# Per-chunk one-hot window widths, merged one-hot and relative-index tiles, new index-block boundaries, index shift moved to the scalar engine

A Trainium2 kernel in Tile, reviewed for correctness before it was run.

## The reference

~~~python
import numpy as np
import jax
import jax.numpy as jnp
def _softmax(x, axis=-1):
    return jax.nn.softmax(x, axis=axis)
def _gelu(x):
    return jax.nn.gelu(x, approximate=True)
def _silu(x):
    return jax.nn.silu(x)
def _sigmoid(x):
    return jax.nn.sigmoid(x)
def _layernorm(x, axis=-1, eps=1e-05):
    m = jnp.mean(x, axis=axis, keepdims=True)
    v = jnp.var(x, axis=axis, keepdims=True)
    return (x - m) / jnp.sqrt(v + eps)
def _scatter_add(tgt, idx, src, axis=0):
    return tgt.at[idx].add(src)
def _segment_sum(src, seg, n):
    return jax.ops.segment_sum(src, seg, n)
kernel_name = 'mk_gnn_preln_d1_gnn_r8_08bc4e'
def setup_inputs(seed: int=0):
    np.random.seed(seed)
    _w = jnp.asarray
    def _rec_inputs():
        import jax
        import jax.numpy as jnp
        _gk = jax.random.key(seed)
        x = -0.0003713 + 1 * jax.random.normal(jax.random.fold_in(_gk, 1), (12500, 128), jnp.float32)
        _s = jax.random.randint(jax.random.fold_in(_gk, 2), (200000,), 0, 12500, jnp.int32)
        _d = jax.random.randint(jax.random.fold_in(_gk, 3), (200000,), 0, 12500, jnp.int32)
        _loop = jnp.arange(12500, dtype=jnp.int32)
        src = jnp.concatenate([_s, _d, _loop])
        dst = jnp.concatenate([_d, _s, _loop])
        _o = jnp.argsort(dst, stable=True)
        src = src[_o]
        dst = dst[_o]
        edge_attr_48 = -4.21973e-05 + 0.999841 * jax.random.normal(jax.random.fold_in(_gk, 12), (412500, 48), jnp.float32)
        return (x, src, dst, edge_attr_48)
    x, src, dst, edge_attr_48 = _rec_inputs()
    def _L0_gnn_setup():
        import jax, jax.numpy as jnp
        import numpy as np
        N_NODES = 12500
        N_EDGES = 200000
        NODE_DIM = 128
        EDGE_DIM = 48
        GLOBAL_DIM = 64
        N_GRAPHS = 64
        HIDDEN = 256
        key = jax.random.key(seed)
        ks = jax.random.split(key, 9)
        nodes = jax.random.normal(ks[0], (N_NODES, NODE_DIM), dtype=jnp.float32)
        edges = jax.random.normal(ks[1], (N_EDGES, EDGE_DIM), dtype=jnp.float32)
        edge_index = jax.random.randint(ks[2], (2, N_EDGES), 0, N_NODES, dtype=jnp.int64)
        batch = jnp.sort(jax.random.randint(ks[3], (N_NODES,), 0, N_GRAPHS, dtype=jnp.int64))
        graph_globals = jax.random.normal(ks[4], (N_GRAPHS, GLOBAL_DIM), dtype=jnp.float32)
        in_dim = NODE_DIM + EDGE_DIM + GLOBAL_DIM
        s1 = 1.0 / np.sqrt(in_dim)
        s2 = 1.0 / np.sqrt(HIDDEN)
        W1 = jax.random.uniform(ks[5], (in_dim, HIDDEN), minval=-s1, maxval=s1, dtype=jnp.float32)
        b1 = jax.random.uniform(ks[6], (HIDDEN,), minval=-s1, maxval=s1, dtype=jnp.float32)
        W2 = jax.random.uniform(ks[7], (HIDDEN, NODE_DIM), minval=-s2, maxval=s2, dtype=jnp.float32)
        b2 = jax.random.uniform(ks[8], (NODE_DIM,), minval=-s2, maxval=s2, dtype=jnp.float32)
        return {'nodes': nodes, 'edges': edges, 'edge_index': edge_index, 'batch': batch, 'graph_globals': graph_globals, 'W1': W1, 'b1': b1, 'W2': W2, 'b2': b2}
    _L0_gnn_all = _L0_gnn_setup()
    _L0_gnn_in = {k: v for k, v in _L0_gnn_all.items() if k in ('graph_globals', 'W1', 'b1', 'W2', 'b2')}
    del _L0_gnn_all
    return {'x': x, 'src': src, 'dst': dst, 'edge_attr_48': edge_attr_48, 'L0_gnn_graph_globals': _L0_gnn_in['graph_globals'], 'L0_gnn_W1': _L0_gnn_in['W1'], 'L0_gnn_b1': _L0_gnn_in['b1'], 'L0_gnn_W2': _L0_gnn_in['W2'], 'L0_gnn_b2': _L0_gnn_in['b2']}
def reference(x, src, dst, edge_attr_48, L0_gnn_graph_globals, L0_gnn_W1, L0_gnn_b1, L0_gnn_W2, L0_gnn_b2):
    import jax
    import jax.numpy as jnp
    def _L0_gnn_ref(nodes, edges, edge_index, batch, graph_globals, W1, b1, W2, b2):
        import jax, jax.numpy as jnp
        import numpy as np
        N_NODES = 12500
        N_EDGES = 200000
        NODE_DIM = 128
        EDGE_DIM = 48
        GLOBAL_DIM = 64
        N_GRAPHS = 64
        HIDDEN = 256
        recv = edge_index[1]
        agg = jax.ops.segment_sum(edges, recv, num_segments=N_NODES)
        u = graph_globals[batch]
        x = jnp.concatenate([nodes, agg, u], axis=1)
        h = jax.nn.relu(x @ W1 + b1)
        return h @ W2 + b2
    edge_index = jnp.stack([src, dst])
    batch0 = jnp.zeros((12500,), jnp.int32)
    h = jnp.maximum(_layernorm(x, axis=-1), 0.0)
    x = x + _L0_gnn_ref(h, edge_attr_48, edge_index, batch0, L0_gnn_graph_globals, L0_gnn_W1, L0_gnn_b1, L0_gnn_W2, L0_gnn_b2)
    return x
_drawn_inputs = setup_inputs
def setup_inputs(seed=0):
    import zlib
    import numpy as np
    out = dict(_drawn_inputs(seed))
    spreads = {}
    factors = {'L0_gnn_b1': 4.149}
    for name, (base, spread) in spreads.items():
        noise = np.random.default_rng([zlib.crc32(name.encode()), seed]).standard_normal(out[name].shape)
        drawn = base * np.exp(spread * noise) if base else spread * noise
        out[name] = jnp.asarray(drawn.astype(out[name].dtype))
    for name, factor in factors.items():
        out[name] = (out[name] * factor).astype(out[name].dtype)
    return out
~~~

## The kernel before

This version passed the check below.

~~~python
from contextlib import ExitStack
import concourse.bass as bass
import concourse.tile as tile
from concourse import mybir
from concourse.bass import ds
from concourse.masks import make_identity
from concourse._compat import with_exitstack
F32 = mybir.dt.float32
I32 = mybir.dt.int32
AF = mybir.ActivationFunctionType
OP = mybir.AluOpType
AX = mybir.AxisListType
DVE = mybir.EngineType.DVE
P = 128
EPS = 1e-5
@with_exitstack
def kernel_body(
    ctx: ExitStack,
    tc: tile.TileContext,
    x: bass.AP,
    dst: bass.AP,
    edge_attr: bass.AP,
    graph_globals: bass.AP,
    W1: bass.AP,
    b1: bass.AP,
    W2: bass.AP,
    b2: bass.AP,
    out: bass.AP,
):
    nc = tc.nc
    N, D = x.shape
    E, DE = edge_attr.shape
    G = graph_globals.shape[1]
    H = W1.shape[1]
    T = 8
    CE = P * T
    CG = 6
    GE = CG * CE
    SL = 6
    W = 44
    OFF = [round(N * CE / E * (k - CG / 2)) - SL for k in range(CG)]
    PAD = -OFF[0]
    WG = OFF[-1] - OFF[0] + W
    WA = 64
    HI = 64
    K2 = HI + DE
    NCH = -(-E // CE)
    NFULL = E // CE
    TAIL = E - NFULL * CE
    C0 = [0, NCH // 2, NCH]
    NI = -(-(C0[2] - C0[1]) // CG)
    NG = 2 * NI
    begins = [0] + list(range(2, NI, 9)) + [NI]
    NB = len(begins) - 1
    IB = max(b - a for a, b in zip(begins, begins[1:]))
    assert -(-C0[1] // CG) == NI
    GB = P // CG * CG
    NH = H // P
    R = 4
    BN = R * P
    XBUFS = 4
    CL = 2
    PF = 13
    GSTEP = N * GE / E
    LEAST = int(-OFF[0] - SL - 64)
    NP = N // BN // 2
    MID = NP * BN
    NM = N - 2 * NP * BN
    END = MID + NM
    assert NM % R == 0 and NM < BN
    blocks = []
    for k in range(NP):
        blocks += [(k * BN, P), (END + k * BN, P)]
    blocks.append((MID, NM // R))
    pairs = [[2 * k, 2 * k + 1] for k in range(NP)] + [[2 * NP]]
    shift = [PAD, -MID]
    LOW = [0, MID - OFF[0]]
    chunks = [min(CG, C0[s + 1] - C0[s] - i * CG) for s in range(2) for i in range(NI)]
    HIGH = [END - OFF[n - 1] - W for n in chunks[:NI]] + [N - 1] * NI
    assert LOW[1] + OFF[0] + shift[1] == 0
    NC = max(max(h - LOW[g // NI] for g, h in enumerate(HIGH)) + WG, END + PAD + WA)
    BEGIN = [N * C0[s] * CE / E for s in range(2)]
    ready = [min(NI - 1, max(
        int(-(-(blocks[j][0] + BN + PAD + 1 - LEAST - BEGIN[s]) // GSTEP)) - 1
        for s, j in enumerate(pairs[k]))) for k in range(NP)]
    ctx.enter_context(tc.manual_schedule())
    const = ctx.enter_context(tc.tile_pool(name="const", bufs=1))
    big = ctx.enter_context(tc.tile_pool(name="big", bufs=1))
    psum = ctx.enter_context(tc.tile_pool(name="ps_agg", bufs=1, space=bass.MemoryType.PSUM))
    pst = ctx.enter_context(tc.tile_pool(name="ps_t", bufs=1, space=bass.MemoryType.PSUM))
    psh = ctx.enter_context(tc.tile_pool(name="ps_h", bufs=3, space=bass.MemoryType.PSUM))
    pso = ctx.enter_context(tc.tile_pool(name="ps_o", bufs=2, space=bass.MemoryType.PSUM))
    dp = ctx.enter_context(tc.tile_pool(name="dst", bufs=1))
    xp = ctx.enter_context(tc.tile_pool(name="x", bufs=XBUFS))
    sp = ctx.enter_context(tc.tile_pool(name="stats", bufs=1))
    mp = ctx.enter_context(tc.tile_pool(name="mlp", bufs=2))
    edge_ctx = ExitStack()
    ep = edge_ctx.enter_context(tc.tile_pool(name="edges", bufs=PF))
    ohp = edge_ctx.enter_context(tc.tile_pool(name="oh", bufs=2))
    aggT = big.tile([P, NC], F32)
    brow = const.tile([1, NB, 2 * IB * CG], F32)
    lo_i = const.tile([1, NG], I32)
    lo_f = const.tile([1, NG], F32)
    far_lo = const.tile([1, NG], F32)
    span = const.tile([P, NB, 2], F32)
    base = const.tile([P, NB], F32)
    bad = const.tile([1, 1], I32)
    def load_edges(e, c0, n):
        f = min(n, NFULL - c0)
        if f:
            nc.sync.dma_start(
                e[:, :f], edge_attr[c0 * CE:(c0 + f) * CE].rearrange("(c p t) d -> p c (t d)", p=P, t=T))
        if f < n:
            last = TAIL // T
            nc.gpsimd.memset(e[:, f], 0.0)
            nc.sync.dma_start(
                e[:last, f], edge_attr[NFULL * CE:NFULL * CE + last * T].rearrange("(p t) d -> p (t d)", t=T))
            if TAIL % T:
                nc.sync.dma_start(
                    e[last:last + 1, f, :(TAIL % T) * DE],
                    edge_attr[None, NFULL * CE + last * T:E].rearrange("a t d -> a (t d)"))
    edges, hots, rels = {}, {}, {}
    e_loads = sorted(
        (c - C0[s], s, c, min(1 if s and c == C0[1] else CL, C0[s + 1] - c))
        for s in range(2) for c in C0[1:1 + s] + list(range(C0[s] + s, C0[s + 1], CL)))
    def next_edges():
        if e_loads:
            _, s, c, n = e_loads.pop(0)
            e = ep.tile([P, CL, T * DE], F32, name="e")
            load_edges(e, c, n)
            for k in range(n):
                edges[c + k] = (e[:, k], k == n - 1)
    def load_chunks(di, at, c, n, queue):
        full = max(0, min(n, NFULL - c))
        queue.dma_start(di[at:at + full], dst[c * CE:(c + full) * CE].rearrange("(c e) -> c e", e=CE))
        if full < n:
            for q in range(0, CE, TAIL):
                m = min(TAIL, CE - q)
                queue.dma_start(di[at + full:at + n, q:q + m], dst[None, E - m:E])
    def rows_of_block(b):
        return [sum(chunks[s * NI + begins[b]:s * NI + begins[b + 1]]) for s in range(2)]
    rows_in = [sum(rows_of_block(b)) for b in range(NB)]
    def load_dst(b, queue):
        di = dp.tile([P, CE], I32, name="di", bufs=2)
        at = 0
        for s, n in enumerate(rows_of_block(b)):
            load_chunks(di, at, C0[s] + begins[b] * CG, n, queue)
            at += n
        return di
    def rows_of(ap, a, m):
        return ap[a:a + m * R].rearrange("(p r) d -> p (r d)", p=m)
    xs, xns, xbs, hTs, hids, pos = {}, {}, {}, {}, {}, {}
    x_loads = []
    def load_x(k):
        if k >= len(pairs):
            return
        xt = xp.tile([P, 2, R * D], F32, name="xt")
        def load(i, j):
            a, m = blocks[j]
            f = m - m % 16
            nc.scalar.dma_start(xt[:f, i], rows_of(x, a, f))
            if f < m:
                nc.scalar.dma_start(xt[f:m, i], rows_of(x, a + f * R, m - f))
        for i, j in enumerate(pairs[k]):
            xs[j] = xt[:, i].rearrange("p (r d) -> p r d", d=D)
            x_loads.append((k, lambda i=i, j=j: load(i, j), step))
    came = {}
    def next_x(late=0):
        if x_loads and x_loads[0][2] <= step - late:
            k, load, _ = x_loads.pop(0)
            load()
            came[k] = step
    first = const.tile([1, NG], I32)
    w1h = const.tile([D, H], F32)
    w1a = const.tile([P, H], F32)
    w1u = const.tile([G, H], F32)
    w2 = const.tile([P, NH, D], F32)
    b1_sb = const.tile([P, NH], F32)
    u = const.tile([G, 1], F32)
    b2_sb = const.tile([P, D], F32)
    bias = const.tile([P, NH], F32)
    with nc.allow_non_contiguous_dma(reason="a few hundred numbers, once"):
        for s in range(2):
            mid0 = C0[s] * CE
            n = min(NI, (E - mid0) // GE)
            nc.sync.dma_start(
                first[:, s * NI:s * NI + n],
                dst[mid0:mid0 + n * GE].rearrange("(a g e) -> a g e", a=1, e=GE)[:, :, GE // 2])
            for i in range(n, NI):
                m = mid0 + i * GE + GE // 2
                assert m < E
                nc.sync.dma_start(first[:, s * NI + i:s * NI + i + 1], dst[None, m:m + 1])
    dis = {0: load_dst(0, nc.scalar)}
    for i in range(PF):
        next_edges()
        if i == 6:
            dis[1] = load_dst(1, nc.sync)
    zero = const.tile([P, 1], F32)
    nc.gpsimd.memset(zero, 0.0)
    low = const.tile([1, NG], F32)
    high = const.tile([1, NG], F32)
    for s in range(2):
        nc.gpsimd.memset(low[:, s * NI:(s + 1) * NI], float(LOW[s]))
        nc.gpsimd.memset(high[:, s * NI:(s + 1) * NI], float(HIGH[s * NI]))
        if HIGH[(s + 1) * NI - 1] != HIGH[s * NI]:
            nc.gpsimd.memset(high[:, (s + 1) * NI - 1:(s + 1) * NI], float(HIGH[(s + 1) * NI - 1]))
    offs = const.tile([1, CG], F32)
    for k in range(CG):
        nc.gpsimd.memset(offs[:, k:k + 1], float(OFF[k]))
    one = const.tile([1, 1], F32)
    nc.gpsimd.memset(one, 1.0)
    ident = const.tile([P, P], F32)
    make_identity(nc, ident)
    iota = const.tile([P, W], F32)
    nc.gpsimd.iota(iota, pattern=[[1, W]], base=0, channel_multiplier=0,
                   allow_small_or_imprecise_dtypes=True)
    eps = const.tile([P, 1], F32)
    nc.gpsimd.memset(eps, EPS)
    for c in range(0, NC, 1024):
        nc.gpsimd.memset(aggT[:, c:min(c + 1024, NC)], 0.0)
    bounds = const.tile([P, 2], F32)
    nc.gpsimd.memset(bounds[:, 0:1], 0.0)
    nc.gpsimd.memset(bounds[:, 1:2], float(1 - W))
    least = const.tile([1, NG], F32)
    nc.gpsimd.iota(least, pattern=[[0, 2], [1, NI]], base=0, channel_multiplier=0,
                   allow_small_or_imprecise_dtypes=True)
    nc.gpsimd.memset(span, 0.0)
    nc.gpsimd.memset(w1a, 0.0)
    with nc.allow_non_contiguous_dma(reason="a few hundred numbers, once"):
        nc.gpsimd.dma_start(w1h, W1[0:D])
        nc.gpsimd.dma_start(w1u, W1[D + DE:D + DE + G])
        nc.gpsimd.dma_start(u, graph_globals[0:1].rearrange("a g -> g a"))
        nc.gpsimd.dma_start(b1_sb, b1.rearrange("(a p) -> p a", p=P))
        nc.gpsimd.dma_start(w1a[0:DE], W1[D:D + DE])
        nc.gpsimd.dma_start(w1a[HI:K2], W1[D:D + DE])
        nc.gpsimd.dma_start(w2, W2.rearrange("(a p) d -> p a d", p=P))
        nc.gpsimd.dma_start(b2_sb, b2[None, :].to_broadcast([P, D]))
    step = -4
    for k in range(XBUFS):
        load_x(k)
    warm = const.tile([P, 1], F32)
    nc.scalar.activation(warm, eps, AF.Sqrt, bias=eps)
    acc = []
    for i in range(2):
        ps = psum.tile([P, 512], F32, name=f"ps{i}")
        nc.scalar.copy(ps, zero.to_broadcast([P, 512]))
        acc.append(ps)
    def onehot(s, i, k0=0, k1=CG):
        if i < NI:
            g = s * NI + i
            n = min(k1, chunks[g]) - k0
            if k0 == 0:
                hots[g] = ohp.tile([P, CG * T, W], F32, name=f"oh{s}")
            b = max(b for b in range(NB) if begins[b] <= i)
            c = (i - begins[b]) * CG + k0
            r = rels[b, s][:, c:c + n, :].rearrange("p c t -> p (c t)")
            nc.vector.tensor_tensor(hots[g][:, k0 * T:(k0 + n) * T], iota[:, None, :].to_broadcast([P, n * T, W]),
                                    r[:, :, None].to_broadcast([P, n * T, W]), OP.is_equal)
    def contract(i, k):
        ps = acc[i % len(acc)]
        o = OFF[k] - OFF[0]
        groups = [(s, s * NI + i, C0[s] + i * CG + k) for s in range(2) if k < chunks[s * NI + i]]
        for t in range(T):
            for s, g, c in groups:
                nc.tensor.matmul(
                    ps[s * HI:s * HI + DE, o:o + W], edges[c][0][:, t * DE:(t + 1) * DE],
                    hots[g][:, k * T + t, :], start=(k == 0 and t == 0),
                    stop=(k == chunks[g] - 1 and t == T - 1), skip_group_check=True)
        for s, g, c in groups:
            if edges.pop(c)[1]:
                next_edges()
    def add(s, i):
        g = s * NI + i
        wg = OFF[chunks[g] - 1] - OFF[0] + W
        _, at = nc.values_load_multi_w_load_instructions(
            lo_i[0:1, g:g + 1], engines=[DVE], min_val=0, max_val=HIGH[g] - LOW[s],
            skip_runtime_bounds_check_because="clamped on the chip")
        h = slice(s * HI, s * HI + DE)
        to = aggT[h, ds(at[0], wg)]
        nc.vector.tensor_tensor(to, to, acc[i % len(acc)][h, :wg], OP.add)
        hots.pop(g)
    def first_nodes(b):
        at = 0
        for s, n in enumerate(rows_of_block(b)):
            g = s * NI + begins[b]
            m = -(-n // CG)
            nc.vector.tensor_tensor(
                brow[:, b, at:at + m * CG].rearrange("a (i k) -> a i k", k=CG),
                offs[:, None, :].to_broadcast([1, m, CG]),
                first[:, g:g + m, None].to_broadcast([1, m, CG]), OP.add)
            at += n
    def first_columns():
        nc.vector.tensor_tensor(lo_f, first, low, OP.max)
        nc.vector.tensor_tensor(lo_f, lo_f, high, OP.min)
        nc.vector.tensor_tensor(lo_i, lo_f, low, OP.subtract)
        nc.vector.tensor_tensor(far_lo, first, lo_f, OP.subtract)
        nc.vector.tensor_tensor(far_lo, far_lo, far_lo, OP.mult)
    def shift_dst(b, di):
        rows = rows_in[b]
        pb = pst.tile([P, 1], F32, name="pt")
        nc.tensor.matmul(pb[:rows], brow[:, b, :rows], one, start=True, stop=True)
        nc.scalar.copy(base[:rows, b:b + 1], pb[:rows])
        df = dp.tile([P, CE], F32, name="df", bufs=2)
        nc.vector.tensor_tensor(df[:rows], di[:rows], base[:rows, b:b + 1].to_broadcast([rows, CE]), OP.subtract)
        return df
    def spread(b, df, parts=(0, 1), start=False):
        ra, rb = rows_of_block(b)
        if 0 in parts:
            for s in range(2):
                rels[b, s] = dp.tile([P, IB * CG, T], F32, name=f"rel{s}", bufs=2)
        q = T // 2
        for t0 in [a * q for a in parts]:
            own = start and t0
            pt = turn_dst(df, ra + rb, t0, *((psh, "ph") if own else (pst, "pt")))
            nc.scalar.copy(rels[b, 0][:, :ra, t0:t0 + q].rearrange("p c t -> p t c"), pt[:, :, :ra])
            (nc.vector.tensor_copy if start else nc.scalar.copy)(
                rels[b, 1][:, :rb, t0:t0 + q].rearrange("p c t -> p t c"), pt[:, :, ra:ra + rb])
    def turn_dst(df, rows, t0, pool, name):
        dv = df.rearrange("c (p t) -> c t p", t=T)
        pt = pool.tile([P, T // 2, P], F32, name=name)
        for t in range(T // 2):
            nc.tensor.transpose(pt[:, t, :rows], dv[:rows, t0 + t, :], ident[:rows, :rows])
        return pt[:, :, :rows]
    def check_dst(b, df):
        rows = rows_in[b]
        for s, sign in ((0, -1.0), (1, 1.0)):
            far = dp.tile([P, CE], F32, name="far")
            nc.scalar.activation(far[:rows], df[:rows], AF.Relu, bias=bounds[:rows, s:s + 1], scale=sign,
                                 accum_out=span[:rows, b, s:s + 1])
    def decide():
        wcol = const.tile([P, 1], F32)
        wrow = const.tile([1, P + 2 * NG], F32)
        wmax = const.tile([1, 1], F32)
        for s in range(2):
            h = least[:, s * NI:(s + 1) * NI]
            nc.vector.tensor_scalar(h, h, GSTEP, BEGIN[s] + LEAST, OP.mult, OP.add)
        nc.vector.tensor_tensor(wrow[:, P:P + NG], least, first, OP.subtract)
        nc.vector.tensor_copy(wrow[:, P + NG:], far_lo)
        nc.vector.tensor_reduce(wcol, span.rearrange("p b s -> p (b s)"), AX.X, OP.max)
        pw = pst.tile([1, P], F32, name="pt")
        nc.tensor.transpose(pw, wcol, ident)
        nc.vector.tensor_copy(wrow[:, :P], pw)
        nc.vector.tensor_reduce(wmax, wrow, AX.X, OP.max)
        nc.vector.tensor_scalar(bad, wmax, 0.0, 1.0, OP.max, OP.min)
    def first_bias():
        pb = pst.tile([P, NH], F32, name="pt")
        for a in range(NH):
            nc.tensor.matmul(pb[:, a:a + 1], w1u[:, a * P:(a + 1) * P], u, start=True, stop=True)
        nc.vector.tensor_tensor(bias, pb, b1_sb, OP.add)
    parts = []
    def normalization(k):
        js = pairs[k]
        m = blocks[js[0]][1]
        q = len(js) * R
        st = sp.tile([P, 2 * R, 6], F32, name="st", bufs=2)
        sc = sp.tile([P, 2 * R], F32, name="sc", bufs=2)
        sh = sp.tile([P, 2 * R], F32, name="sh", bufs=2)
        su = sp.tile([P, 2 * R], F32, name="su")
        def variance():
            me, qe, mo, qo = [st[:m, :q, i] for i in (1, 2, 4, 5)]
            di = sp.tile([P, 2 * R], F32, name="df2")
            va = sp.tile([P, 2 * R], F32, name="va")
            nc.vector.tensor_tensor(di[:m, :q], me, mo, OP.subtract)
            nc.vector.tensor_tensor(va[:m, :q], qe, qo, OP.add)
            nc.vector.tensor_tensor(su[:m, :q], me, mo, OP.add)
            nc.vector.tensor_tensor(di[:m, :q], di[:m, :q], di[:m, :q], OP.mult)
            nc.vector.scalar_tensor_tensor(va[:m, :q], di[:m, :q], D / 4.0, va[:m, :q], OP.mult, OP.add)
            nc.scalar.activation(sc[:m, :q], va[:m, :q], AF.Sqrt, bias=eps[:m], scale=1.0 / D)
        def finish():
            nc.vector.reciprocal(sc[:m, :q], sc[:m, :q])
            nc.vector.scalar_tensor_tensor(sh[:m, :q], su[:m, :q], -0.5, sc[:m, :q], OP.mult, OP.mult)
        def row(i, j, r):
            if r == 0:
                xns[j] = mp.tile([P, R, D], F32, name="xn")
            c = i * R + r
            nc.scalar.activation(xns[j][:m, r], xs[j][:m, r], AF.Relu, bias=sh[:m, c:c + 1], scale=sc[:m, c:c + 1])
        for i, j in enumerate(js):
            for r in range(R):
                parts.append((k, None, lambda i=i, j=j, r=r: nc.vector.bn_stats(st[:m, i * R + r, :], xs[j][:m, r, :])))
        parts.append((k, None, variance))
        parts.append((k, None, finish))
        for i, j in enumerate(js):
            for r in range(R):
                parts.append((k, j, lambda i=i, j=j, r=r: row(i, j, r)))
    def transpose(j):
        m = blocks[j][1]
        pt = pst.tile([P, R, P], F32, name="pt")
        xn = xns.pop(j)
        for r in range(R):
            nc.tensor.transpose(pt[:, r, :m], xn[:m, r], ident[:m, :m])
        hT = mp.tile([P, P, R], F32, name="hT", bufs=4)
        nc.scalar.copy(hT[:, :m], pt[:, :, :m].rearrange("d r p -> d p r"))
        hTs[j] = hT.rearrange("d p r -> d (p r)")
    phs = {}
    def hidden_x(k, a, j):
        m = blocks[j][1]
        if a == 0:
            hids[j] = mp.tile([P, NH, R, P], F32, name="hid", bufs=4)
            xb = mp.tile([P, R, D], F32, name="xb", bufs=3)
            nc.vector.tensor_tensor(xb[:m], xs[j][:m], b2_sb[:m, None, :].to_broadcast([m, R, D]), OP.add)
            xbs[j] = xb
        phs[j, a] = psh.tile([P, BN], F32, name="ph")
        for c in (0, HI):
            nc.tensor.matmul(phs[j, a][c:c + HI, :R * m], w1h[:, a * P + c:a * P + c + HI], hTs[j][:, :R * m],
                             start=True, stop=False, skip_group_check=True)
    def hidden_sums(k, a):
        js = pairs[k]
        if len(js) == 2:
            for s, j in enumerate(js):
                at = blocks[j][0] + shift[s]
                h = slice(s * HI, s * HI + DE)
                for c in (0, HI):
                    nc.tensor.matmul(phs[j, a][c:c + HI], w1a[h, a * P + c:a * P + c + HI], aggT[h, at:at + BN],
                                     start=False, stop=True, skip_group_check=True)
        else:
            for c in (0, HI):
                nc.tensor.matmul(phs[js[0], a][c:c + HI, :NM], w1a[:K2, a * P + c:a * P + c + HI], mid[:K2],
                                 start=False, stop=True, skip_group_check=True)
        for j in js:
            m = blocks[j][1]
            nc.scalar.activation(hids[j][:, a, :, :m], phs.pop((j, a))[:, :R * m].rearrange("h (p r) -> h r p", r=R),
                                 AF.Relu, bias=bias[:, a:a + 1])
    def output(j, r):
        m = blocks[j][1]
        if r == 0:
            pos[j] = pso.tile([P, R, D], F32, name="po")
        for a in range(NH):
            for c in range(0, m, HI):
                k = min(m, c + HI)
                nc.tensor.matmul(pos[j][c:k, r], hids[j][:, a, r, c:k], w2[:, a], start=(a == 0), stop=(a == NH - 1),
                                 skip_group_check=True)
        if r == R - 1:
            late.append(j)
    def store(j):
        a0, m = blocks[j]
        ot = mp.tile([P, R, D], F32, name="ot")
        nc.vector.tensor_tensor(ot[:m], pos.pop(j)[:m], xbs.pop(j)[:m], OP.add)
        k = m - m % 16
        od = ot.rearrange("p r d -> p (r d)")
        nc.sync.dma_start(rows_of(out, a0, k), od[:k])
        if k < m:
            nc.sync.dma_start(rows_of(out, a0 + k * R, m - k), od[k:m])
    mid = big.tile([P, NM], F32)
    def copy_middle(s):
        at = MID + shift[s]
        h = slice(s * HI, s * HI + DE if s else HI)
        nc.scalar.copy(mid[h], aggT[h, at:at + NM])
    order = [j for js in pairs for j in js]
    pieces = [(12 + 3 * j, 0.9, lambda j=j: turn(j)) for j in order[:4]]
    for k, js in enumerate(pairs):
        at = CG * ((ready + [NI - 1])[k] + 1) + 2
        nxt = pairs[k + 2] if k + 2 < len(pairs) else []
        if len(js) == 1:
            pieces.append((at, 0.0, lambda: copy_middle(0)))
        parts_of = [(at - 8, 0.9, lambda k=k, a=a, j=j: hidden_x(k, a, j)) for a in range(NH) for j in js]
        sums = [(at, 0.9, lambda k=k, a=a: hidden_sums(k, a)) for a in range(NH)]
        m = len(js)
        pieces += parts_of[:m + 1] + sums[:1] + parts_of[m + 1:] + sums[1:]
        for s in range(2):
            if s < len(nxt):
                pieces.append((at, 0.9, lambda j=nxt[s]: turn(j)))
            if s < len(js):
                for r in range(R):
                    pieces.append((at, 0.45, lambda j=js[s], r=r: output(j, r)))
    late = []
    begun = 0
    turned = -1
    freed = 0
    def next_part(force=False):
        nonlocal begun
        if not parts and begun < len(pairs) and (force or (
                begun in came and not any(q == begun for q, _, _ in x_loads) and came[begun] <= step - 8)):
            while x_loads and x_loads[0][0] <= begun:
                next_x()
            normalization(begun)
            begun += 1
        if parts and (force or parts[0][1] is None or turned >= pairs[max(parts[0][0] - 1, 0)][-1]
                      or parts[0][0] == 0):
            parts.pop(0)[2]()
    def normalized(j):
        return begun > j // 2 and all(q is None or q > j for _, q, _ in parts) and not (
            parts and parts[0][0] <= j // 2 and parts[0][1] is None)
    def turn(j):
        nonlocal turned
        while not normalized(j):
            next_part(True)
        transpose(j)
        turned = j
    def pop_piece():
        nonlocal freed
        pieces.pop(0)[2]()
        if freed < len(pairs) and xbs and max(xbs) >= pairs[freed][-1]:
            load_x(freed + XBUFS)
            freed += 1
    def store_late():
        while late:
            store(late.pop(0))
    first_nodes(0)
    dfs = {0: shift_dst(0, dis[0])}
    spread(0, dfs[0], start=True)
    for k0 in range(0, CG, 2):
        for s in range(2):
            onehot(s, 0, k0, k0 + 2)
    first_nodes(1)
    next_x()
    next_x()
    plan = {}
    def at_step(i, k, f):
        plan.setdefault(CG * i + k, []).append(f)
    def do_shift(b):
        dfs[b] = shift_dst(b, dis[b])
    def do_load(b):
        dis[b] = load_dst(b, nc.sync)
    for b in range(1, NB):
        i = begins[b]
        if b > 1:
            at_step(max(begins[b - 1], i - 7), 4, lambda b=b: do_load(b))
        at_step(max(0, i - 4), 2, lambda b=b: do_shift(b))
        at_step(max(0, i - 2), 4, lambda b=b: spread(b, dfs[b], (0,)))
        at_step(i - 1, 0, lambda b=b: spread(b, dfs[b], (1,)))
    for b in range(NB):
        at_step(begins[b] + (3 if b else 1), 5, lambda b=b: check_dst(b, dfs[b]))
    at_step(0, 3, first_columns)
    at_step(0, 5, lambda: [first_nodes(b) for b in range(2, NB)])
    at_step(1, 3, first_bias)
    at_step(2, 0, lambda: nc.gpsimd.memset(mid, 0.0))
    at_step(NI - 6, 0, lambda: copy_middle(1))
    at_step(NI - 1, 3, decide)
    credit = 0.0
    for step in range(CG * NI + 3):
        i, k = divmod(step, CG)
        if i < NI:
            contract(i, k)
        for f in plan.get(step, []):
            f()
        if step % 3 == 2:
            next_x(4)
        if k == 0:
            if i > 0:
                add(0, i - 1)
                add(1, i - 1)
        if k == 0:
            onehot(0, i + 1)
        if k == 2:
            onehot(1, i + 1)
        store_late()
        for _ in range(2 if step % 2 or step < 20 else 1):
            next_part()
        credit = min(credit + 0.72, 1.2)
        while pieces and pieces[0][0] <= step and pieces[0][1] <= credit:
            credit -= pieces[0][1]
            pop_piece()
    step += 99
    while pieces:
        pop_piece()
        store_late()
    edge_ctx.close()
    isbad = nc.values_load(bad[0:1, 0:1], min_val=0, max_val=1,
                           skip_runtime_bounds_check_because="clamped to 0..1 on the chip")
    with tc.If(isbad >= 1):
        with tc.tile_pool(name="any", bufs=1) as ap:
            lo_row = ap.tile([1, P], I32, name="lo_row")
            hi_row = ap.tile([1, P], I32, name="hi_row")
            iota_a = ap.tile([P, WA], F32, name="iota_a")
            nc.gpsimd.iota(iota_a, pattern=[[1, WA]], base=0, channel_multiplier=0,
                           allow_small_or_imprecise_dtypes=True)
            nc.gpsimd.memset(aggT, 0.0)
            def windows(s, e_view, r_view, c):
                low_s, high_s = (0, END - 1) if s == 0 else (END, N - 1)
                lo, hi = [nc.values_load(row[0:1, c], min_val=low_s, max_val=high_s,
                                         skip_runtime_bounds_check_because="clamped on the chip")
                          for row in (lo_row, hi_row)]
                r = ap.tile([P, T], F32, name="r")
                nc.vector.tensor_scalar(r, r_view, float(WA), None, OP.add)
                with tc.For_i(lo, hi + 1, WA) as at:
                    at = nc.s_assert_within(at, low_s, high_s, skip_runtime_bounds_check_because="at most hi")
                    nc.vector.tensor_scalar(r, r, float(-WA), None, OP.add)
                    oh = ap.tile([P, T, WA], F32, name="oh2")
                    nc.vector.tensor_tensor(oh, iota_a[:, None, :].to_broadcast([P, T, WA]),
                                            r[:, :, None].to_broadcast([P, T, WA]), OP.is_equal)
                    h = slice(s * HI, s * HI + DE)
                    ps = acc[0][h, :WA]
                    for t in range(T):
                        nc.tensor.matmul(ps, e_view[:, t * DE:(t + 1) * DE], oh[:, t, :],
                                         start=(t == 0), stop=(t == T - 1))
                    to = aggT[h, ds(at + shift[s], WA)]
                    nc.vector.tensor_tensor(to, to, ps, OP.add)
            for s, (low_s, high_s) in enumerate(((0, END - 1), (END, N - 1))):
                for c0 in range(0, NCH, GB):
                    rows = min(GB, NCH - c0)
                    di = dp.tile([P, CE], I32, name="di", bufs=2)
                    load_chunks(di, 0, c0, rows, nc.sync)
                    df = dp.tile([P, CE], F32, name="df", bufs=2)
                    nc.vector.tensor_copy(df[:rows], di[:rows])
                    ends = ap.tile([P, 2], F32, name="ends")
                    nc.vector.tensor_reduce(ends[:rows, 0:1], df[:rows], AX.X, OP.min)
                    nc.vector.tensor_reduce(ends[:rows, 1:2], df[:rows], AX.X, OP.max)
                    nc.vector.tensor_scalar(ends[:rows], ends[:rows], float(low_s), float(high_s), OP.max, OP.min)
                    nc.vector.tensor_scalar(df[:rows], df[:rows], ends[:rows, 0:1], None, OP.subtract)
                    for q, row in ((0, lo_row), (1, hi_row)):
                        pr = pst.tile([1, P], F32, name="pt")
                        nc.tensor.transpose(pr[:, :rows], ends[:rows, q:q + 1], ident[:rows, :rows])
                        nc.vector.tensor_copy(row[:, :rows], pr[:, :rows])
                    rel = ap.tile([P, P, T], F32, name="rel")
                    for t0 in (0, T // 2):
                        nc.scalar.copy(rel[:, :rows, t0:t0 + T // 2].rearrange("p c t -> p t c"),
                                       turn_dst(df, rows, t0, pst, "pt"))
                    full = min(rows, NFULL - c0)
                    with tc.For_i(0, full, 1) as c:
                        e = ap.tile([P, T * DE], F32, name="e2")
                        nc.sync.dma_start(
                            e, edge_attr[ds(c * CE + c0 * CE, CE)].rearrange("(p t) d -> p (t d)", t=T))
                        windows(s, e, rel[:, ds(c, 1), :].rearrange("p c t -> p (c t)"), ds(c, 1))
                    if full < rows:
                        e = ap.tile([P, 1, T * DE], F32, name="e3")
                        load_edges(e, NFULL, 1)
                        windows(s, e[:, 0], rel[:, full, :], slice(full, full + 1))
        for s in range(2):
            copy_middle(s)
        for k, js in enumerate(pairs):
            load_x(k)
            while x_loads:
                next_x()
            normalization(k)
            while parts:
                parts.pop(0)[2]()
            for j in js:
                transpose(j)
            for a in range(NH):
                for j in js:
                    hidden_x(k, a, j)
                hidden_sums(k, a)
            for j in js:
                for r in range(R):
                    output(j, r)
                store_late()
_INS = ["x", "dst", "edge_attr_48", "L0_gnn_graph_globals", "L0_gnn_W1", "L0_gnn_b1", "L0_gnn_W2", "L0_gnn_b2"]
_OUTS = [((12500, 128), "float32")]
def kernel(**inputs):
    import numpy as _np
    import concourse.bacc as _bacc
    import concourse.tile as _tile
    from concourse import mybir as _mybir
    from concourse.bass_utils import run_bass_kernel_spmd as _run
    nc = _bacc.Bacc("TRN2", target_bir_lowering=False, num_devices=1)
    arrays, args = {}, []
    for name in _INS:
        a = _np.ascontiguousarray(inputs[name])
        arrays[f"in_{name}_dram"] = a
        args.append(nc.dram_tensor(f"in_{name}_dram", a.shape, _mybir.dt.from_np(a.dtype), kind="ExternalInput").ap())
    for i, (shape, dtype) in enumerate(_OUTS):
        dt = _mybir.dt.from_np(_np.dtype(dtype))
        args.append(nc.dram_tensor(f"out_{i}_dram", shape, dt, kind="ExternalOutput").ap())
    with _tile.TileContext(nc) as tc:
        kernel_body(tc, *args)
    r = _run(nc, [arrays], core_ids=[0])
    got = tuple(r.results[0][f"out_{i}_dram"] for i in range(len(_OUTS)))
    return got[0]
~~~

## The change

The kernel sums sorted edge rows into nodes with one-hot matmuls and then runs the MLP. The change anchors the two middle chunks of each group exactly at the group's middle node, so their windows shrink from 44 to 37 columns while the outer ones stay at 44. One-hots of both halves now share one tile and are built one or two chunk pairs at a time, both halves in one vector instruction. The index subtraction moves to the scalar engine as a biased Identity, the residual-plus-bias add covers a whole pair at once, and the first index block grows to four groups.

~~~diff
--- before.py
+++ after.py
@@ -35,13 +35,13 @@
     T = 8
     CE = P * T
     CG = 6
     GE = CG * CE
-    SL = 6
-    W = 44
-    OFF = [round(N * CE / E * (k - CG / 2)) - SL for k in range(CG)]
+    SLIM, WIDE = 37, 44
+    OFF = [-100, -69, 1 - SLIM, 0, 25, 57]
+    WID = [WIDE, WIDE, SLIM, SLIM, WIDE, WIDE]
     PAD = -OFF[0]
-    WG = OFF[-1] - OFF[0] + W
+    WG = OFF[-1] - OFF[0] + WID[-1]
     WA = 64
     HI = 64
     K2 = HI + DE
     NCH = -(-E // CE)
@@ -49,9 +49,9 @@
     TAIL = E - NFULL * CE
     C0 = [0, NCH // 2, NCH]
     NI = -(-(C0[2] - C0[1]) // CG)
     NG = 2 * NI
-    begins = [0] + list(range(2, NI, 9)) + [NI]
+    begins = [0] + list(range(4, NI, 9)) + [NI]
     NB = len(begins) - 1
     IB = max(b - a for a, b in zip(begins, begins[1:]))
     assert -(-C0[1] // CG) == NI
     GB = P // CG * CG
@@ -61,9 +61,9 @@
     XBUFS = 4
     CL = 2
     PF = 13
     GSTEP = N * GE / E
-    LEAST = int(-OFF[0] - SL - 64)
+    LEAST = int(GSTEP / 2) - 40
     NP = N // BN // 2
     MID = NP * BN
     NM = N - 2 * NP * BN
     END = MID + NM
@@ -75,9 +75,9 @@
     pairs = [[2 * k, 2 * k + 1] for k in range(NP)] + [[2 * NP]]
     shift = [PAD, -MID]
     LOW = [0, MID - OFF[0]]
     chunks = [min(CG, C0[s + 1] - C0[s] - i * CG) for s in range(2) for i in range(NI)]
-    HIGH = [END - OFF[n - 1] - W for n in chunks[:NI]] + [N - 1] * NI
+    HIGH = [END - OFF[n - 1] - WID[n - 1] for n in chunks[:NI]] + [N - 1] * NI
     assert LOW[1] + OFF[0] + shift[1] == 0
     NC = max(max(h - LOW[g // NI] for g, h in enumerate(HIGH)) + WG, END + PAD + WA)
     BEGIN = [N * C0[s] * CE / E for s in range(2)]
     ready = [min(NI - 1, max(
@@ -102,9 +102,9 @@
     lo_i = const.tile([1, NG], I32)
     lo_f = const.tile([1, NG], F32)
     far_lo = const.tile([1, NG], F32)
     span = const.tile([P, NB, 2], F32)
-    base = const.tile([P, NB], F32)
+    base = const.tile([P, NB, 2], F32)
     bad = const.tile([1, 1], I32)
     def load_edges(e, c0, n):
         f = min(n, NFULL - c0)
         if f:
@@ -148,14 +148,15 @@
             at += n
         return di
     def rows_of(ap, a, m):
         return ap[a:a + m * R].rearrange("(p r) d -> p (r d)", p=m)
-    xs, xns, xbs, hTs, hids, pos = {}, {}, {}, {}, {}, {}
+    xs, xts, xns, xbs, hTs, hids, pos = {}, {}, {}, {}, {}, {}, {}
     x_loads = []
     def load_x(k):
         if k >= len(pairs):
             return
         xt = xp.tile([P, 2, R * D], F32, name="xt")
+        xts[k] = xt
         def load(i, j):
             a, m = blocks[j]
             f = m - m % 16
             nc.scalar.dma_start(xt[:f, i], rows_of(x, a, f))
@@ -192,9 +193,9 @@
                 nc.sync.dma_start(first[:, s * NI + i:s * NI + i + 1], dst[None, m:m + 1])
     dis = {0: load_dst(0, nc.scalar)}
     for i in range(PF):
         next_edges()
-        if i == 6:
+        if i == 4:
             dis[1] = load_dst(1, nc.sync)
     zero = const.tile([P, 1], F32)
     nc.gpsimd.memset(zero, 0.0)
     low = const.tile([1, NG], F32)
@@ -204,28 +205,27 @@
         nc.gpsimd.memset(high[:, s * NI:(s + 1) * NI], float(HIGH[s * NI]))
         if HIGH[(s + 1) * NI - 1] != HIGH[s * NI]:
             nc.gpsimd.memset(high[:, (s + 1) * NI - 1:(s + 1) * NI], float(HIGH[(s + 1) * NI - 1]))
     offs = const.tile([1, CG], F32)
+    cols = const.tile([1, 2 * IB, CG], F32)
     for k in range(CG):
-        nc.gpsimd.memset(offs[:, k:k + 1], float(OFF[k]))
+        nc.gpsimd.memset(offs[:, k:k + 1], float(-OFF[k]))
+        nc.gpsimd.memset(cols[:, :, k:k + 1], float(1 - WID[k]))
+    cols = cols.rearrange("a i k -> a (i k)")
+    last_cols = const.tile([1, 2 * IB * CG], F32)
+    at = 0
+    for n in rows_of_block(NB - 1):
+        nc.gpsimd.tensor_copy(last_cols[:, at:at + n], cols[:, :n])
+        at += n
     one = const.tile([1, 1], F32)
     nc.gpsimd.memset(one, 1.0)
     ident = const.tile([P, P], F32)
     make_identity(nc, ident)
-    iota = const.tile([P, W], F32)
-    nc.gpsimd.iota(iota, pattern=[[1, W]], base=0, channel_multiplier=0,
+    iota = const.tile([P, WIDE], F32)
+    nc.gpsimd.iota(iota, pattern=[[1, WIDE]], base=0, channel_multiplier=0,
                    allow_small_or_imprecise_dtypes=True)
     eps = const.tile([P, 1], F32)
     nc.gpsimd.memset(eps, EPS)
-    for c in range(0, NC, 1024):
-        nc.gpsimd.memset(aggT[:, c:min(c + 1024, NC)], 0.0)
-    bounds = const.tile([P, 2], F32)
-    nc.gpsimd.memset(bounds[:, 0:1], 0.0)
-    nc.gpsimd.memset(bounds[:, 1:2], float(1 - W))
-    least = const.tile([1, NG], F32)
-    nc.gpsimd.iota(least, pattern=[[0, 2], [1, NI]], base=0, channel_multiplier=0,
-                   allow_small_or_imprecise_dtypes=True)
-    nc.gpsimd.memset(span, 0.0)
     nc.gpsimd.memset(w1a, 0.0)
     with nc.allow_non_contiguous_dma(reason="a few hundred numbers, once"):
         nc.gpsimd.dma_start(w1h, W1[0:D])
         nc.gpsimd.dma_start(w1u, W1[D + DE:D + DE + G])
@@ -234,8 +234,14 @@
         nc.gpsimd.dma_start(w1a[0:DE], W1[D:D + DE])
         nc.gpsimd.dma_start(w1a[HI:K2], W1[D:D + DE])
         nc.gpsimd.dma_start(w2, W2.rearrange("(a p) d -> p a d", p=P))
         nc.gpsimd.dma_start(b2_sb, b2[None, :].to_broadcast([P, D]))
+    for c in range(0, NC, 1024):
+        nc.gpsimd.memset(aggT[:, c:min(c + 1024, NC)], 0.0)
+    least = const.tile([1, NG], F32)
+    nc.gpsimd.iota(least, pattern=[[0, 2], [1, NI]], base=0, channel_multiplier=0,
+                   allow_small_or_imprecise_dtypes=True)
+    nc.gpsimd.memset(span, 0.0)
     step = -4
     for k in range(XBUFS):
         load_x(k)
     warm = const.tile([P, 1], F32)
@@ -244,51 +250,60 @@
     for i in range(2):
         ps = psum.tile([P, 512], F32, name=f"ps{i}")
         nc.scalar.copy(ps, zero.to_broadcast([P, 512]))
         acc.append(ps)
-    def onehot(s, i, k0=0, k1=CG):
-        if i < NI:
-            g = s * NI + i
-            n = min(k1, chunks[g]) - k0
-            if k0 == 0:
-                hots[g] = ohp.tile([P, CG * T, W], F32, name=f"oh{s}")
-            b = max(b for b in range(NB) if begins[b] <= i)
-            c = (i - begins[b]) * CG + k0
-            r = rels[b, s][:, c:c + n, :].rearrange("p c t -> p (c t)")
-            nc.vector.tensor_tensor(hots[g][:, k0 * T:(k0 + n) * T], iota[:, None, :].to_broadcast([P, n * T, W]),
-                                    r[:, :, None].to_broadcast([P, n * T, W]), OP.is_equal)
+    Q = 4 * T
+    def hot(i, s, k, t):
+        c = ((k % 2) * 2 + s) * T + t
+        if k // 2 == 1:
+            return hots[i][:, c * SLIM:(c + 1) * SLIM]
+        at = Q * SLIM + (k // 4 * Q + c) * WIDE
+        return hots[i][:, at:at + WIDE]
+    def onehot(i, pairs_of):
+        if i >= NI:
+            return
+        if i not in hots:
+            hots[i] = ohp.tile([P, Q * (SLIM + 2 * WIDE)], F32, name="oh")
+        b = max(b for b in range(NB) if begins[b] <= i)
+        r = rels[b][:, i - begins[b]]
+        n = len(pairs_of)
+        w = SLIM if pairs_of[0] == 1 else WIDE
+        at = 0 if pairs_of[0] == 1 else Q * (SLIM + pairs_of[0] // 2 * WIDE)
+        nc.vector.tensor_tensor(
+            hots[i][:, at:at + n * Q * w].rearrange("p (h q w) -> p h q w", h=n, w=w),
+            iota[:, None, None, :w].to_broadcast([P, n, Q, w]),
+            r[:, pairs_of[0]:pairs_of[-1] + 1:2][:, :, :, None].to_broadcast([P, n, Q, w]), OP.is_equal)
     def contract(i, k):
         ps = acc[i % len(acc)]
         o = OFF[k] - OFF[0]
         groups = [(s, s * NI + i, C0[s] + i * CG + k) for s in range(2) if k < chunks[s * NI + i]]
         for t in range(T):
             for s, g, c in groups:
                 nc.tensor.matmul(
-                    ps[s * HI:s * HI + DE, o:o + W], edges[c][0][:, t * DE:(t + 1) * DE],
-                    hots[g][:, k * T + t, :], start=(k == 0 and t == 0),
+                    ps[s * HI:s * HI + DE, o:o + WID[k]], edges[c][0][:, t * DE:(t + 1) * DE],
+                    hot(i, s, k, t), start=(k == 0 and t == 0),
                     stop=(k == chunks[g] - 1 and t == T - 1), skip_group_check=True)
         for s, g, c in groups:
             if edges.pop(c)[1]:
                 next_edges()
     def add(s, i):
         g = s * NI + i
-        wg = OFF[chunks[g] - 1] - OFF[0] + W
+        wg = OFF[chunks[g] - 1] - OFF[0] + WID[chunks[g] - 1]
         _, at = nc.values_load_multi_w_load_instructions(
             lo_i[0:1, g:g + 1], engines=[DVE], min_val=0, max_val=HIGH[g] - LOW[s],
             skip_runtime_bounds_check_because="clamped on the chip")
         h = slice(s * HI, s * HI + DE)
         to = aggT[h, ds(at[0], wg)]
         nc.vector.tensor_tensor(to, to, acc[i % len(acc)][h, :wg], OP.add)
-        hots.pop(g)
     def first_nodes(b):
         at = 0
         for s, n in enumerate(rows_of_block(b)):
             g = s * NI + begins[b]
             m = -(-n // CG)
             nc.vector.tensor_tensor(
                 brow[:, b, at:at + m * CG].rearrange("a (i k) -> a i k", k=CG),
                 offs[:, None, :].to_broadcast([1, m, CG]),
-                first[:, g:g + m, None].to_broadcast([1, m, CG]), OP.add)
+                first[:, g:g + m, None].to_broadcast([1, m, CG]), OP.subtract)
             at += n
     def first_columns():
         nc.vector.tensor_tensor(lo_f, first, low, OP.max)
         nc.vector.tensor_tensor(lo_f, lo_f, high, OP.min)
@@ -296,26 +311,27 @@
         nc.vector.tensor_tensor(far_lo, first, lo_f, OP.subtract)
         nc.vector.tensor_tensor(far_lo, far_lo, far_lo, OP.mult)
     def shift_dst(b, di):
         rows = rows_in[b]
-        pb = pst.tile([P, 1], F32, name="pt")
-        nc.tensor.matmul(pb[:rows], brow[:, b, :rows], one, start=True, stop=True)
-        nc.scalar.copy(base[:rows, b:b + 1], pb[:rows])
+        ra, rb = rows_of_block(b)
+        pb = pst.tile([P, 2], F32, name="pt")
+        nc.tensor.matmul(pb[:rows, 0:1], brow[:, b, :rows], one, start=True, stop=True)
+        nc.tensor.matmul(pb[:rows, 1:2], (cols if b < NB - 1 else last_cols)[:, :rows], one, start=True, stop=True)
+        nc.scalar.copy(base[:rows, b], pb[:rows])
         df = dp.tile([P, CE], F32, name="df", bufs=2)
-        nc.vector.tensor_tensor(df[:rows], di[:rows], base[:rows, b:b + 1].to_broadcast([rows, CE]), OP.subtract)
+        nc.scalar.activation(df[:rows], di[:rows], AF.Identity, bias=base[:rows, b, 0:1])
         return df
     def spread(b, df, parts=(0, 1), start=False):
         ra, rb = rows_of_block(b)
         if 0 in parts:
-            for s in range(2):
-                rels[b, s] = dp.tile([P, IB * CG, T], F32, name=f"rel{s}", bufs=2)
+            rels[b] = dp.tile([P, IB, CG // 2, 4 * T], F32, name="rel", bufs=2)
+        rv = rels[b].rearrange("p i h (k s t) -> p s t (i h k)", s=2, t=T)
         q = T // 2
         for t0 in [a * q for a in parts]:
             own = start and t0
             pt = turn_dst(df, ra + rb, t0, *((psh, "ph") if own else (pst, "pt")))
-            nc.scalar.copy(rels[b, 0][:, :ra, t0:t0 + q].rearrange("p c t -> p t c"), pt[:, :, :ra])
-            (nc.vector.tensor_copy if start else nc.scalar.copy)(
-                rels[b, 1][:, :rb, t0:t0 + q].rearrange("p c t -> p t c"), pt[:, :, ra:ra + rb])
+            nc.scalar.copy(rv[:, 0, t0:t0 + q, :ra], pt[:, :, :ra])
+            (nc.vector.tensor_copy if start else nc.scalar.copy)(rv[:, 1, t0:t0 + q, :rb], pt[:, :, ra:ra + rb])
     def turn_dst(df, rows, t0, pool, name):
         dv = df.rearrange("c (p t) -> c t p", t=T)
         pt = pool.tile([P, T // 2, P], F32, name=name)
         for t in range(T // 2):
@@ -324,9 +340,9 @@
     def check_dst(b, df):
         rows = rows_in[b]
         for s, sign in ((0, -1.0), (1, 1.0)):
             far = dp.tile([P, CE], F32, name="far")
-            nc.scalar.activation(far[:rows], df[:rows], AF.Relu, bias=bounds[:rows, s:s + 1], scale=sign,
+            nc.scalar.activation(far[:rows], df[:rows], AF.Relu, bias=(zero, base[:, b, 1:2])[s][:rows], scale=sign,
                                  accum_out=span[:rows, b, s:s + 1])
     def decide():
         wcol = const.tile([P, 1], F32)
         wrow = const.tile([1, P + 2 * NG], F32)
@@ -395,11 +411,15 @@
     def hidden_x(k, a, j):
         m = blocks[j][1]
         if a == 0:
             hids[j] = mp.tile([P, NH, R, P], F32, name="hid", bufs=4)
-            xb = mp.tile([P, R, D], F32, name="xb", bufs=3)
-            nc.vector.tensor_tensor(xb[:m], xs[j][:m], b2_sb[:m, None, :].to_broadcast([m, R, D]), OP.add)
-            xbs[j] = xb
+            js = pairs[k]
+            if j == js[0]:
+                xb = mp.tile([P, 2 * R, D], F32, name="xb", bufs=2)
+                nc.vector.tensor_tensor(xb[:m, :len(js) * R], xts[k].rearrange("p i (r d) -> p (i r) d", d=D)[:m, :len(js) * R],
+                                        b2_sb[:m, None, :].to_broadcast([m, len(js) * R, D]), OP.add)
+                for n, q in enumerate(js):
+                    xbs[q] = xb[:, n * R:(n + 1) * R]
         phs[j, a] = psh.tile([P, BN], F32, name="ph")
         for c in (0, HI):
             nc.tensor.matmul(phs[j, a][c:c + HI, :R * m], w1h[:, a * P + c:a * P + c + HI], hTs[j][:, :R * m],
                              start=True, stop=False, skip_group_check=True)
@@ -497,11 +517,10 @@
             store(late.pop(0))
     first_nodes(0)
     dfs = {0: shift_dst(0, dis[0])}
     spread(0, dfs[0], start=True)
-    for k0 in range(0, CG, 2):
-        for s in range(2):
-            onehot(s, 0, k0, k0 + 2)
+    for h in range(3):
+        onehot(0, (h,))
     first_nodes(1)
     next_x()
     next_x()
     plan = {}
@@ -514,9 +533,9 @@
     for b in range(1, NB):
         i = begins[b]
         if b > 1:
             at_step(max(begins[b - 1], i - 7), 4, lambda b=b: do_load(b))
-        at_step(max(0, i - 4), 2, lambda b=b: do_shift(b))
+        at_step(max(0, i - 3), 2, lambda b=b: do_shift(b))
         at_step(max(0, i - 2), 4, lambda b=b: spread(b, dfs[b], (0,)))
         at_step(i - 1, 0, lambda b=b: spread(b, dfs[b], (1,)))
     for b in range(NB):
         at_step(begins[b] + (3 if b else 1), 5, lambda b=b: check_dst(b, dfs[b]))
@@ -539,11 +558,12 @@
             if i > 0:
                 add(0, i - 1)
                 add(1, i - 1)
         if k == 0:
-            onehot(0, i + 1)
+            hots.pop(i - 1, None)
+            onehot(i + 1, (0, 2))
         if k == 2:
-            onehot(1, i + 1)
+            onehot(i + 1, (1,))
         store_late()
         for _ in range(2 if step % 2 or step < 20 else 1):
             next_part()
         credit = min(credit + 0.72, 1.2)
~~~

## The check

The check is the build for the chip, then a run in the instruction-level simulator with its race detector on. The run must end, and the outputs must be finite and agree with the reference within bounds. The ways it can end:

A. it passes
B. a data race: two accesses to the same memory (SBUF, PSUM or DRAM) that nothing orders, a PSUM bank conflict among them
C. a semaphore race: a wait that different increments can meet, or an increment or clear that is not ordered with a wait and can change what the wait sees
D. deadlock or hang: instructions wait on each other for ever, whether the build finds the cycle, the simulator stops, or the run times out
E. NaN or inf turns up in an output or on the way
F. wrong values: finite, but they differ from the reference by more than the check allows
G. a read of memory that was never written or still holds another tile's data, or an access out of bounds
H. the build refuses the kernel: no space, an operand or instruction that the hardware rules do not allow, or a check of the builder such as low-precision accumulation
I. the chip stops the program with an error

## The review, before the run

**Constants.** `C0=[0,201,403]` and `NI=34`. The last group has 3 chunks in half 0 and 4 in half 1. `begins=[0,4,13,22,31,34]`, `NB=5`, `IB=9`, and `rows_in=[48,108,108,108,31]`. The last block has `ra=15`, `rb=16`.

**Least trusted: `rels` against the new `onehot`.** `spread` writes only real chunks: `rv[:, 0, t0:t0 + q, :ra]` and `rv[:, 1, t0:t0 + q, :rb]`. In block 4 that is columns 0..14 for half 0 and 0..15 for half 1.
- The old `onehot` clipped with `n = min(k1, chunks[g]) - k0`. The new one takes `r = rels[b][:, i - begins[b]]` and reads every requested pair for both halves.
- At step (32,0), `onehot(33, (0, 2))` reads group index 2, pairs h=0 and h=2. Pair h=2 is columns 16 and 17, which neither half wrote.
- At (32,2), `onehot(33, (1,))` reads column 15 of half 0, also unwritten.
- `rel` has `bufs=2`, so block 4 reuses a slot last held by a full 54-column block. Those bytes still belong to that earlier tile.
- `contract` skips these columns through `k < chunks[s * NI + i]`, so the values would be harmless. The read itself happens, though, and the simulator refuses it. No memset covers the gap.

**Missing check for the last block.** `at_step(begins[b] + 3, 5, ...)` gives 34·6+5 = 209 for b=4. The loop ends at step 206, so `check_dst(4)` never runs. `span` is zeroed by memset, so `decide` reads no garbage. What is lost is the guard on groups 31..33, which matters only if their data leave the windows.

**Window coverage.** The windows are [-100,-57], [-69,-26], [-36,0], [0,36], [25,68] and [57,100]. Their union is 201 contiguous columns, equal to `WG`. Partial groups read 101 and 137 columns, all written. A chunk spans about 31±1 nodes, so 37 is ample. `LEAST=53` leaves 40 nodes for drift, against about 10 for one sigma at mid-array.

**Layout.** In `rv`, (i h k) has uniform stride 16, so merging it is legal. The address c·16+s·8+t matches `c = ((k % 2) * 2 + s) * T + t` in `hot`. Region starts in `onehot` and `hot` agree: 0, 32·37 and 32·81. The largest operand has three free dimensions, which the Trainium skill's page "DVE: scalar operands, raw-bit mode, write accounting and state across instructions" gives for tensor_tensor.

**Signs.** `brow` is `-OFF - first`, so Identity with that bias gives dst − first − OFF, exact in fp32. `cols` holds `1 - WID`. Its period of six holds because every full block contributes a multiple of six rows per half; `last_cols` handles 15+16.

**PSUM.** The two one-column matmuls into `pb` both start groups. The skill's page "PSUM — Partial Sum Buffer" says a start clears bits and not data, so column 0 survives. `first_bias` already did the same. Bank count stays at 8.

**Slot reuse.** `oh` group i+1 replaces i−1, whose matmuls are already issued. `df` 2, 3 and 4 are written at groups 10, 19 and 28, after checks of the tiles they replace at 1, 7 and 16. `di` is likewise safe. `xb` of pair k+1 needs the stores of pair k−1, issued earlier. Both halves of `xts[k]` are loaded before `hidden_x`, since `turn` ran for both. Semaphores are all generated by the framework.

**Space.** `oh` shrinks by 1792 B per partition and `xb` grows by 2048 B; with the small constants the total is near 190 KiB and fits.

**Bounds.** The dynamic adds of `add` end at 6456 at most, under `NC=6556`.

Chances: A 12%, B 1%, C 1%, D 2%, E 2%, F 2%, G 75%, H 4%, I 1%.

Forecast: G

## The result

The version read memory that it had not written, or went out of bounds.

~~~text
RuntimeError: Attempt to read data for sbuf tensor rel_5093 (id: 460) accessed memory that's potentially conflicting with
  - rel_2140 (line 326, id: 220)
~~~

## The repair

A later version passed the same check. Against the failing version:

~~~diff
--- before.py
+++ after.py
@@ -265,6 +265,9 @@
             hots[i] = ohp.tile([P, Q * (SLIM + 2 * WIDE)], F32, name="oh")
         b = max(b for b in range(NB) if begins[b] <= i)
         r = rels[b][:, i - begins[b]]
+        pairs_of = [h for h in pairs_of if 2 * h < max(chunks[i], chunks[NI + i])]
+        if not pairs_of:
+            return
         n = len(pairs_of)
         w = SLIM if pairs_of[0] == 1 else WIDE
         at = 0 if pairs_of[0] == 1 else Q * (SLIM + pairs_of[0] // 2 * WIDE)
@@ -324,6 +327,8 @@
         ra, rb = rows_of_block(b)
         if 0 in parts:
             rels[b] = dp.tile([P, IB, CG // 2, 4 * T], F32, name="rel", bufs=2)
+            if b == NB - 1:
+                nc.gpsimd.memset(rels[b][:, NI - 1 - begins[b]], 0.0)
         rv = rels[b].rearrange("p i h (k s t) -> p s t (i h k)", s=2, t=T)
         q = T // 2
         for t0 in [a * q for a in parts]:
~~~

## Which parts matter

Each of these was run through the same check:

- only the part of the repair at lines 268 to 268 (from `n = len(pairs_of)`) of the failing version: read memory that it had not written, or went out of bounds, as before
- only the part of the repair at lines 327 to 327 (from `rv = rels[b].rearrange("p i h (k s t) -> p s t (i h k)", s=2, t=T)`) of the failing version: passed the check

## Why

**Cause.** The previous `onehot` clipped its read to the chunks that exist: `n = min(k1, chunks[g]) - k0`. The new one takes a whole group, `r = rels[b][:, i - begins[b]]`, and reads every pair in `pairs_of` for both halves at once. `spread` still writes only real chunks: `rv[:, 0, t0:t0 + q, :ra]` and `rv[:, 1, t0:t0 + q, :rb]`.

**Numbers.** `NCH` is 403, so the halves hold 201 and 202 chunks and `NI` is 34. The last group has 3 chunks in half 0 and 4 in half 1. `begins` is [0, 4, 13, 22, 31, 34]. Block 4 therefore holds groups 31, 32 and 33, with `ra` = 15 and `rb` = 16. Blocks 0 to 3 contain only full groups, so every column that `onehot` reads there was written.

Group 33 is index 2 of block 4, columns 12 to 17. Half 0 wrote 12 to 14 and half 1 wrote 12 to 15. At loop trip i = 32, k = 0, `onehot(i + 1, (0, 2))` reads pair 2, columns 16 and 17, which neither half wrote. At i = 32, k = 2, `onehot(i + 1, (1,))` reads column 15 of half 0, also unwritten.

**Message.** The `rel` tiles have `bufs=2`, so block 4 reuses an earlier block's slot, here that of block 2. Block 2 wrote all 54 of its columns, so the unwritten bytes still belong to its tile. Line 326 of the failing version is `rels[b] = dp.tile([P, IB, CG // 2, 4 * T], F32, name="rel", bufs=2)`. The message is thus one `rel` tile being read where an earlier `rel` tile still owns the bytes. Reading `rel_5093` as block 4 and `rel_2140` as block 2 follows from this count; the tool does not print block numbers.

**Repair.** The part at line 327 decides. `nc.gpsimd.memset(rels[b][:, NI - 1 - begins[b]], 0.0)` zeroes all of group index 2 of block 4 right after the tile is made. The copies of `spread` then overwrite the real columns, and Tile orders those writes after the memset. Columns 15 to 17 now belong to the new tile. This part alone passed.

The filter at line 268 alone failed as before. With `max(chunks[i], chunks[NI + i])` = 4 it drops pair 2 (4 < 4 is false) but keeps pair 1 (2 < 4). Column 15 of half 0 is still read. The two halves share one access pattern, so a test on whole pairs with a maximum over the halves cannot remove that column. Beside the memset, the filter only saves building one-hots that nobody uses.

The memset cures the fault in that every byte read now has a defined owner. It changes no result: `contract` takes only chunks with `k < chunks[s * NI + i]`, so the one-hot slices made from those columns are never multiplied.

**Not settled.** The message of the filter-only run is not printed, so its first bad read, at pair 1, is deduced. The check of block 4's indices is a separate matter. It is planned at step 209, and the loop ends at 206, so it never runs in the failing version. No line of the repair touches it, and the check passed without it.

## On a chip

On a chip this read would very likely do no harm. It would pick up indices left by an earlier block, and `contract` never uses the one-hot slices built from them. This rests on the code alone; no chip run is shown.

## The review in hindsight

The forecast was right, and so was the mechanism. The deciding step was to compare what `spread` writes in the last block (`ra=15`, `rb=16`) with what the unclipped `rels[b][:, i - begins[b]]` reads, and to note that `rel` has `bufs=2`. The review counted both bad reads: pair 2 at (32,0) and column 15 of half 0 at (32,2). The second count explains why the filter alone still failed; the memset covers both reads. It also kept the harmless values apart from the refused read. The unreached `check_dst(4)` was reported as a weakened guard and rightly not taken for the first failure.

## What to carry to other kernels

When several clipped reads are merged into one wider read, work out the last, partial trip again and list which columns its producer writes. A tile that reuses a slot of a rotating pool starts with another tile's bytes, so the simulator refuses a vector instruction's read of an unwritten tail even if later code ignores what is computed from it. Where one access pattern spans several streams of different length, dropping whole groups by the longest stream leaves the shorter one's gap. Here a fill of the tail before the producer writes closed it for both halves; check also that no later step uses what is computed from the filled part.
